# A change to a kernel

A Trainium2 kernel in Tile for eight cores. Each change is traced through the code before it is run; then its result is given, and at the end why.

## The inputs

From the reference program:

~~~python
kernel_name = 'mk_adj_preln_d1_adj_r2_ff9b28'
_drawn_inputs = setup_float32
def setup_float32(seed: int=0):
    np.random.seed(seed)
    _w = jnp.asarray
    def _rec_inputs():
        import jax
        import jax.numpy as jnp
        _gk = jax.random.key(0)
        x = -0.0005963 + 1.001 * jax.random.normal(jax.random.fold_in(_gk, 1), (2048, 256), jnp.float32)
        _w = (1.0 + jnp.arange(2048, dtype=jnp.float32)) ** (-0.5)
        _w = _w / _w.mean()
        _pij = jnp.clip(0.0078125 * _w[:, None] * _w[None, :], 0.0, 1.0)
        _a = jax.random.uniform(jax.random.fold_in(_gk, 2), (2048, 2048)) < _pij
        _af = _a.astype(jnp.float32)
        adj = _af
        return (x, adj)
    x, adj = _rec_inputs()
    def _L0_gnn_setup():
        import jax, jax.numpy as jnp
        import numpy as np
        N = 3072
        D_IN = 256
        D_OUT = 256
        DENSITY = 0.005
        key = jax.random.key(0)
        ks = jax.random.split(key, 12)
        x = jax.random.normal(ks[0], (N, D_IN), dtype=jnp.float32)
        adj_a = (jax.random.uniform(ks[1], (N, N)) < DENSITY).astype(jnp.float32)
        adj_b = (jax.random.uniform(ks[2], (N, N)) < DENSITY).astype(jnp.float32)
        W_sa = jax.random.normal(ks[3], (D_IN, D_OUT), dtype=jnp.float32) * (1.414 / np.sqrt(D_IN + D_OUT))
        a_sa = jax.random.normal(ks[4], (1, 2 * D_OUT), dtype=jnp.float32) * (1.414 / np.sqrt(1 + 2 * D_OUT))
        stdv = 1.0 / np.sqrt(D_OUT)
        W_gcnb = jax.random.uniform(ks[5], (D_IN, D_OUT), minval=-stdv, maxval=stdv, dtype=jnp.float32)
        b_gcnb = jax.random.uniform(ks[6], (D_OUT,), minval=-stdv, maxval=stdv, dtype=jnp.float32)
        s = 1.0 / np.sqrt(2 * D_IN)
        Wa = jax.random.uniform(ks[7], (1, 2 * D_IN), minval=-s, maxval=s, dtype=jnp.float32)
        ba = jax.random.uniform(ks[8], (1,), minval=-s, maxval=s, dtype=jnp.float32)
        Wb = jax.random.uniform(ks[9], (1, 2 * D_IN), minval=-s, maxval=s, dtype=jnp.float32)
        bb = jax.random.uniform(ks[10], (1,), minval=-s, maxval=s, dtype=jnp.float32)
        return {'x': x, 'adj_a': adj_a, 'adj_b': adj_b, 'W_sa': W_sa, 'a_sa': a_sa, 'W_gcnb': W_gcnb, 'b_gcnb': b_gcnb, 'Wa': Wa, 'ba': ba, 'Wb': Wb, 'bb': bb}
    _L0_gnn_all = _L0_gnn_setup()
    _L0_gnn_in = {k: v for k, v in _L0_gnn_all.items() if k in ('W_sa', 'a_sa', 'W_gcnb', 'b_gcnb', 'Wa', 'ba', 'Wb', 'bb')}
    del _L0_gnn_all
    return {'x': x, 'adj': adj, 'L0_gnn_W_sa': _L0_gnn_in['W_sa'], 'L0_gnn_a_sa': _L0_gnn_in['a_sa'], 'L0_gnn_W_gcnb': _L0_gnn_in['W_gcnb'], 'L0_gnn_b_gcnb': _L0_gnn_in['b_gcnb'], 'L0_gnn_Wa': _L0_gnn_in['Wa'], 'L0_gnn_ba': _L0_gnn_in['ba'], 'L0_gnn_Wb': _L0_gnn_in['Wb'], 'L0_gnn_bb': _L0_gnn_in['bb']}
def setup_float32(seed=0):
    import zlib
    import numpy as np
    out = dict(_drawn_inputs(seed))
    spreads = {}
    factors = {'L0_gnn_W_sa': 2.942, 'L0_gnn_a_sa': 8.0, 'L0_gnn_b_gcnb': 23.426, 'L0_gnn_Wa': 4.262}
    for name, (base, spread) in spreads.items():
        noise = np.random.default_rng([zlib.crc32(name.encode()), seed]).standard_normal(out[name].shape)
        drawn = base * np.exp(spread * noise) if base else spread * noise
        out[name] = jnp.asarray(drawn.astype(out[name].dtype))
    for name, factor in factors.items():
        out[name] = (out[name] * factor).astype(out[name].dtype)
    return out
def setup_inputs():
    return {k: jnp.asarray(v).astype(jnp.bfloat16) for k, v in setup_float32(0).items()}
~~~

## The kernel

This version passes the check below.

~~~python
from concourse import mybir
from concourse.masks import make_identity
from concourse.libnrt import logical_to_physical_core_id, PhysicalAddress, get_dma_mask_from_physical
F32 = mybir.dt.float32
BF = mybir.dt.bfloat16
F16 = mybir.dt.float16
OP = mybir.AluOpType
ACT = mybir.ActivationFunctionType
C8 = ("core_a", "core_b", "hbm")
def input_shard_spec():
    return {"x": (C8, None), "adj": (C8, None)}
def kernel(tc, ins, outs):
    nc = tc.nc
    x, adj, out = ins["x"], ins["adj"], outs[0]
    W_sa, a_sa, W_g, b_g = ins["L0_gnn_W_sa"], ins["L0_gnn_a_sa"], ins["L0_gnn_W_gcnb"], ins["L0_gnn_b_gcnb"]
    Wa, ba, Wb, bb = ins["L0_gnn_Wa"], ins["L0_gnn_ba"], ins["L0_gnn_Wb"], ins["L0_gnn_bb"]
    D = 256
    ET_ = mybir.EngineType
    with tc.sbuf_pool(name="sb", bufs=1) as p, tc.psum_pool(name="rot", bufs=4) as rp, \
            tc.psum_pool(name="acc", bufs=1) as accp, \
            tc.manual_schedule(engines={ET_.PE, ET_.DVE, ET_.Activation, ET_.Pool, ET_.SP}):
        xs = p.tile([128, 2, D], BF, name="xs")
        arow = p.tile([1, 512], BF, name="arow")
        rows = p.tile([1, 512 * 2 + 256 + 2], BF, name="rows")
        wsa = p.tile([128, 2, D], BF, name="wsa")
        ad = [p.tile([128, 2, 512], BF, name="ad%d" % k) for k in range(4)]
        wg = p.tile([128, 2, D], BF, name="wg")
        av = adj[:, :].rearrange("(t p) j -> p t j", p=128)
        nc.sync.dma_start(out=xs[:], in_=x[:, :].rearrange("(t p) d -> p t d", p=128))
        nc.scalar.dma_start(out=wsa[:], in_=W_sa[:, :].rearrange("(k p) d -> p k d", p=128))
        nc.sync.dma_start(out=arow[:], in_=a_sa[:, :])
        def load_adj(eng, k):
            eng.dma_start(out=ad[k][:], in_=av[:, :, k * 512:(k + 1) * 512])
        load_adj(nc.scalar, 0)
        load_adj(nc.sync, 1)
        nc.sync.dma_start(out=rows[:, 0:512], in_=Wa[:, :])
        nc.sync.dma_start(out=rows[:, 512:1024], in_=Wb[:, :])
        load_adj(nc.sync, 2)
        nc.sync.dma_start(out=rows[:, 1024:1280], in_=b_g[:].unsqueeze(0))
        nc.sync.dma_start(out=rows[:, 1280:1281], in_=ba[:].unsqueeze(0))
        nc.sync.dma_start(out=rows[:, 1281:1282], in_=bb[:].unsqueeze(0))
        epst = p.tile([128, 1], F32, name="epst")
        nc.vector.memset(epst[:], 1e-5)
        sq = p.tile([128, 4], F32, name="sq")
        nc.scalar.activation(sq[:, 2:3], epst[:], ACT.Sqrt)
        ones = p.tile([128, 256], BF, name="ones")
        nc.vector.memset(ones[:], 1.0)
        ident = p.tile([128, 128], BF, name="ident")
        make_identity(nc, ident[:])
        lneps = p.tile([128, 1], F32, name="lneps")
        nc.vector.memset(lneps[:], -11.512925464970229)
        oall = p.tile([128, 2, 8, 256], BF, name="oall")
        hall = [p.tile([128, 8, D], BF, name="hall%d" % t) for t in range(2)]
        wall = [p.tile([128, 8, D + 2], BF, name="wall%d" % t) for t in range(2)]
        srall = p.tile([128, 8, 4], F32, name="srall")
        y = p.tile([128, 2, D], BF, name="y")
        AH = accp.tile([128, 2, 256], F32, name="AH")
        EH = [accp.tile([128, D + 2], F32, name="EH%d" % i) for i in range(2)]
        PB = accp.tile([128, 2, D], F32, name="PB")
        def bank(shape, dt, name):
            return rp.tile(shape, dt, name=name, tag="rot")
        def warm(n):
            for _ in range(n):
                nc.tensor.matmul(PB[:, 0, :], ones[:, 0:128], ones[:], start=True, stop=True)
        st = p.tile([128, 2, 6], F32, name="st")
        mv = p.tile([128, 2, 2], F32, name="mv")
        rstd = p.tile([128, 2], F32, name="rstd")
        g = p.tile([128, 2, D], BF, name="g")
        h = [p.tile([128, D], BF, name="h%d" % t) for t in range(2)]
        nc.vector.bn_stats(st[:, 0, :], xs[:, 0, :])
        nc.vector.bn_aggr(mv[:, 0, :], st[:, 0, :])
        nc.scalar.activation(sq[:, 0:1], mv[:, 0, 1:2], ACT.Sqrt, bias=epst[:])
        nc.vector.bn_stats(st[:, 1, :], xs[:, 1, :])
        nc.vector.tensor_scalar(g[:, 0, :], xs[:, 0, :], mv[:, 0, 0:1], 0.0, op0=OP.subtract, op1=OP.max)
        nc.vector.reciprocal(rstd[:, 0:1], sq[:, 0:1])
        nc.vector.bn_aggr(mv[:, 1, :], st[:, 1, :])
        nc.vector.tensor_scalar_mul(h[0][:], g[:, 0, :], rstd[:, 0:1])
        warm(10)
        pac = bank([128, 2, 2], F32, "pac")
        for ko in range(2):
            for s_ in range(2):
                nc.tensor.matmul(pac[:, ko, s_:s_ + 1], arow[0:1, s_ * 256 + ko * 128:s_ * 256 + (ko + 1) * 128], ones[0:1, 0:1], start=True, stop=True)
        acol = p.tile([128, 2, 2], BF, name="acol")
        nc.scalar.copy(acol[:], pac[:])
        wsaT = p.tile([128, 2, D], BF, name="wsaT")
        pw = bank([128, 2, D], BF, "pw")
        for k in range(2):
            for ko in range(2):
                nc.tensor.transpose(pw[:, ko, k * 128:(k + 1) * 128], wsa[:, k, ko * 128:(ko + 1) * 128], ident[:])
        nc.scalar.activation(sq[:, 1:2], mv[:, 1, 1:2], ACT.Sqrt, bias=epst[:])
        nc.scalar.copy(wsaT[:], pw[:])
        nc.scalar.activation(sq[:, 3:4], sq[:, 2:3], ACT.Exp)
        nc.vector.tensor_scalar(g[:, 1, :], xs[:, 1, :], mv[:, 1, 0:1], 0.0, op0=OP.subtract, op1=OP.max)
        nc.vector.reciprocal(rstd[:, 1:2], sq[:, 1:2])
        nc.vector.tensor_scalar_mul(h[1][:], g[:, 1, :], rstd[:, 1:2])
        hw = [p.tile([128, D + 2], BF, name="hw%d" % t) for t in range(2)]
        for t in range(2):
            nc.gpsimd.memset(hw[t][:, D:D + 2], 1.0)
        adT = p.tile([128, 2, 8, 256], BF, name="adT")
        Q = p.tile([128, 2, 8, 256], BF, name="Q")
        pts = {}
        def adj_t(k):
            pt = bank([128, 2, 2, 256], BF, "pt")
            for r in range(2):
                for t in range(2):
                    for ih in range(2):
                        c = (r * 2 + t) * 128
                        nc.tensor.transpose(pt[:, t, r, ih * 128:(ih + 1) * 128], ad[k][:, ih, c:c + 128], ident[:])
            pts[k] = pt
        def adj_evac(k, on_act):
            sl = adT[:, :, 2 * k:2 * k + 2, :]
            (nc.scalar.copy if on_act else nc.vector.tensor_copy)(sl, pts[k][:])
        def adj_mask(k):
            nc.vector.tensor_scalar(Q[:, :, 2 * k:2 * k + 2, :], adT[:, :, 2 * k:2 * k + 2, :], 0.0, None, op0=OP.not_equal)
        hT = p.tile([128, 2, 256], BF, name="hT")
        ph = bank([128, 2, 256], BF, "ph")
        def h_transpose(t):
            for k in range(2):
                nc.tensor.transpose(ph[:, k, t * 128:(t + 1) * 128], h[t][:, k * 128:(k + 1) * 128], ident[:])
        pwl = bank([128, 2, 2], F32, "pwl")
        warm(2)
        h_transpose(0)
        warm(1)
        h_transpose(1)
        for k in range(2):
            for ko in range(2):
                nc.tensor.matmul(pwl[:, k, :], wsaT[:, ko, k * 128:(k + 1) * 128], acol[:, ko, :], start=(ko == 0), stop=(ko == 1))
        wc = p.tile([128, 2, 2], BF, name="wc")
        nc.vector.tensor_copy(hT[:], ph[:])
        nc.vector.tensor_copy(wc[:], pwl[:])
        adj_t(0)
        prow = bank([128, 2, 2], F32, "prow")
        for t in range(2):
            for k in range(2):
                nc.tensor.matmul(prow[:, t, :], hT[:, k, t * 128:(t + 1) * 128], wc[:, k, :], start=(k == 0), stop=(k == 1))
        wl = p.tile([128, 2, 128], BF, name="wl")
        nc.vector.tensor_copy(wl[:], wc[:, :, 0:1].to_broadcast([128, 2, 128]))
        sr = p.tile([128, 4], F32, name="sr")
        nc.vector.tensor_scalar_mul(sr[:, 0:2], prow[:, :, 1], 100.0 / 99.0)
        nc.vector.tensor_scalar_mul(sr[:, 2:4], prow[:, :, 1], 1.0 / 99.0)
        nc.vector.memset(ad[3][0:1, 0, 0:1], 0.0)
        load_adj(nc.sync, 3)
        psl = bank([128, 256], F32, "psl")
        for k in range(2):
            nc.tensor.matmul(psl[:], wl[:, k, :], hT[:, k, :], start=(k == 0), stop=(k == 1))
        SL = p.tile([128, 256], F16, name="SL")
        nc.vector.tensor_copy(SL[:], psl[:])
        adj_evac(0, True)
        adj_t(1)
        adj_evac(1, True)
        slown = p.tile([128, 2], F32, name="slown")
        nc.scalar.copy(slown[:], prow[:, :, 0])
        pg = bank([128, 8], F32, "pg")
        for n, base in enumerate((0, 512)):
            for q in range(4):
                nc.tensor.matmul(pg[:, n * 4 + q:n * 4 + q + 1], rows[0:1, base + q * 128:base + (q + 1) * 128], ones[0:1, 0:1], start=True, stop=True)
        pgv = pg[:].rearrange("p (n h k) -> p h k n", n=2, h=2)
        wcol = p.tile([128, 2, 2, 2], BF, name="wcol")
        nc.scalar.copy(wcol[:], pgv)
        phw = bank([128, 2, D], F32, "phw")
        for t in range(2):
            for k in range(2):
                nc.tensor.matmul(phw[:, t, :], hT[:, k, t * 128:(t + 1) * 128], wsa[:, k, :], start=(t == 0 and k == 0), stop=(t == 1 and k == 1))
        for t in range(2):
            nc.scalar.copy(hw[t][:, 0:D], phw[:, t, :])
        adj_t(2)
        with tc.collective(replica_groups=[list(range(8))], shared_outs=[srall[:], hall[0][:], hall[1][:], wall[0][:], wall[1][:], oall[:]], sems=7) as cc:
            s = cc.sems
            def gather(dst, src, sem):
                inc = cc.remote_dma_broadcast_einops(dst[:], src[:], remote_sem=sem, repeat="R p f -> S p R f")
                cc.wait_inc(sem, inc, acquire=[dst[:]])
            gather(hall[0], h[0], s[1])
            gather(srall, sr, s[0])
            gather(hall[1], h[1], s[2])
            gather(wall[0], hw[0], s[5])
            gather(wall[1], hw[1], s[6])
            M = p.tile([128, 2, 8, 256], F16, name="M")
            X = p.tile([128, 2, 8, 256], BF, name="X")
            ET = p.tile([128, 2, 8, 256], BF, name="ET")
            def m_part(ts, rs):
                for t in ts:
                    for r in rs:
                        nc.vector.tensor_scalar(M[:, t, r, :], SL[:], srall[:, r, t:t + 1], srall[:, r, 2 + t:3 + t], op0=OP.add, op1=OP.max)
            def sel(a, ts, rs):
                return a[:, ts[0]:ts[-1] + 1, rs[0]:rs[-1] + 1, :]
            def x_part(ts, rs):
                nc.scalar.activation(sel(X, ts, rs), sel(M, ts, rs), ACT.Exp, scale=-0.99)
            def tt_part(eng, ts, rs):
                eng.tensor_tensor(sel(ET, ts, rs), sel(X, ts, rs), sel(Q, ts, rs), op=OP.mult)
            def a_part(t, rs, start=False, stop=False):
                for r in rs:
                    for k in range(2):
                        nc.tensor.matmul(AH[:, k, :], hall[t][:, r, k * 128:(k + 1) * 128], adT[:, t, r, :],
                                         start=(start and r == rs[0] and k == 0), stop=(stop and r == rs[-1] and k == 1))
            def e_part(ih, t, rs, start=False, stop=False):
                for r in rs:
                    nc.tensor.matmul(EH[ih][:], ET[:, t, r, ih * 128:(ih + 1) * 128], wall[t][:, r, :],
                                     start=(start and r == rs[0]), stop=(stop and r == rs[-1]))
            xh = p.tile([128, 2, D], F32, name="xh")
            nc.gpsimd.tensor_scalar_add(xh[:], xs[:], 0.5)
            m_part([0], range(0, 3))
            x_part([0], range(0, 3))
            adj_evac(2, False)
            adj_mask(0)
            m_part([0], range(3, 6))
            x_part([0], range(3, 6))
            adj_mask(1)
            nc.vector.memset(wg[0:1, 0, 0:1], 0.0)
            nc.sync.dma_start(out=wg[:], in_=W_g[:, :].rearrange("(k p) d -> p k d", p=128))
            tt_part(nc.vector, [0], range(0, 3))
            adj_mask(2)
            tt_part(nc.gpsimd, [0], range(3, 6))
            m_part([1], range(0, 3))
            a_part(0, range(0, 6), start=True)
            for ih in range(2):
                nc.tensor.matmul(PB[:, ih, :], ones[0:1, 0:128], rows[:, 1024:1280], start=(ih == 0), stop=False)
            prow2 = bank([128, 2, 2], F32, "prow2")
            for t in range(2):
                nc.tensor.matmul(prow2[:, t, :], ones[0:1, 0:128], rows[0:1, 1280:1282], start=(t == 0), stop=False)
            for t in range(2):
                for k in range(2):
                    nc.tensor.matmul(prow2[:, t, :], hT[:, k, t * 128:(t + 1) * 128], wcol[:, 1, k, :], start=False, stop=(t == 1 and k == 1))
            gown = p.tile([128, 2, 2], F32, name="gown")
            nc.scalar.copy(gown[:], prow2[:])
            eps = p.tile([128, 2], F32, name="eps")
            nc.scalar.activation(eps[:], slown[:], ACT.Exp, scale=0.01, bias=lneps[:])
            a_part(1, range(0, 6))
            adj_t(3)
            adj_evac(3, True)
            x_part([1], range(0, 3))
            m_part([1], range(3, 6))
            x_part([1], range(3, 6))
            tt_part(nc.gpsimd, [1], range(0, 3))
            m_part([0, 1], range(6, 8))
            adj_mask(3)
            tt_part(nc.vector, [1], range(3, 6))
            e_part(0, 0, range(0, 3), start=True)
            e_part(1, 0, range(0, 3), start=True)
            a_part(0, range(6, 8))
            a_part(1, range(6, 8), stop=True)
            AHs = p.tile([128, 2, 256], BF, name="AHs")
            nc.scalar.copy(AHs[:], AH[:])
            x_part([0, 1], range(6, 8))
            tt_part(nc.vector, [0, 1], range(6, 8))
            e_part(0, 0, range(3, 6))
            e_part(1, 0, range(3, 6))
            e_part(0, 1, range(0, 3))
            e_part(1, 1, range(0, 3))
            PG = bank([128, 2, 2], F32, "PG")
            for ih in range(2):
                for k in range(2):
                    nc.tensor.matmul(PG[:, ih, :], AHs[:, k, ih * 128:(ih + 1) * 128], wcol[:, 0, k, :], start=(ih == 0 and k == 0), stop=(ih == 1 and k == 1))
            for ih in range(2):
                for k in range(2):
                    nc.tensor.matmul(PB[:, ih, :], AHs[:, k, ih * 128:(ih + 1) * 128], wg[:, k, :], start=False, stop=(ih == 1 and k == 1))
            e_part(0, 1, range(3, 6))
            e_part(0, 0, range(6, 8))
            e_part(0, 1, range(6, 8), stop=True)
            e_part(1, 1, range(3, 6))
            e_part(1, 0, range(6, 8))
            e_part(1, 1, range(6, 8), stop=True)
            gl = p.tile([128, 2, 2], F32, name="gl")
            gt = p.tile([128, 2, 2], F32, name="gt")
            gate = p.tile([128, 2, 2], F32, name="gate")
            z1 = p.tile([128, 2, D], F32, name="z1")
            nc.vector.tensor_tensor(gl[:], PG[:], gown[:], op=OP.add)
            nc.scalar.activation(gt[:], gl[:], ACT.Tanh, scale=0.5)
            nc.vector.tensor_scalar(gate[:], gt[:], 0.5, 0.5, op0=OP.mult, op1=OP.add)
            for ih in range(2):
                nc.scalar.activation(z1[:, ih, :], PB[:, ih, :], ACT.Copy, scale=gate[:, ih, 1:2])
            den = p.tile([128, 2, 4], F32, name="den")
            z = p.tile([128, 2, D], F32, name="z")
            th = p.tile([128, 2, D], F32, name="th")
            for ih in range(2):
                nc.vector.tensor_tensor(den[:, ih, 0:1], EH[ih][:, D:D + 1], eps[:, ih:ih + 1], op=OP.add)
                nc.vector.reciprocal(den[:, ih, 1:2], den[:, ih, 0:1])
                nc.vector.tensor_tensor(den[:, ih, 2:3], den[:, ih, 1:2], gate[:, ih, 0:1], op=OP.mult)
                nc.vector.scalar_tensor_tensor(z[:, ih, :], EH[ih][:, 0:D], den[:, ih, 2:3], z1[:, ih, :], op0=OP.mult, op1=OP.add)
                nc.scalar.activation(th[:, ih, :], z[:, ih, :], ACT.Tanh, scale=0.5)
                nc.vector.scalar_tensor_tensor(y[:, ih, :], th[:, ih, :], 0.5, xh[:, ih, :], op0=OP.mult, op1=OP.add)
            ov = out[:, :].rearrange("(r t p) d -> p t r d", r=8, t=2)
            for arm in tc.SwitchCoreId([mybir.EngineType.Pool, mybir.EngineType.SP], n=128):
                rank = arm.logical % 8
                pd = logical_to_physical_core_id(arm.logical - rank, arm.node_id_4, trn_type="TRN2")
                dst = PhysicalAddress.from_phys(pd, node_id=arm.node_id_4)
                mask = get_dma_mask_from_physical(arm.pa.phys, pd)
                for ih in range(2):
                    if rank:
                        cc.remote_dma(oall[:, ih, rank], y[:, ih], remote_sem=s[3 + ih], pid=dst.pnc, routing_id=dst.rid, dma_engine_mask=mask)
                if rank == 0:
                    for ih in range(2):
                        tot = sum(bin(get_dma_mask_from_physical(logical_to_physical_core_id(arm.logical + r, arm.node_id_4, trn_type="TRN2"), pd)).count("1") for r in range(1, 8))
                        cc.wait_inc(s[3 + ih], tot, acquire=[oall[:, ih]])
                        nc.sync.dma_start(out=ov[:, ih, 1:8], in_=oall[:, ih, 1:8])
            for ih in range(2):
                nc.scalar.dma_start(out=ov[:, ih, 0], in_=y[:, ih])
~~~

## The check

Each version is built for the chip and then run in the instruction-level simulator with its race detector on. The run must end, and the outputs must be finite and agree with the reference within bounds. A version can fail by a data race, a semaphore race, a deadlock, NaN or inf, wrong values, a read of memory that it has not written, or a refusal by the build. The simulator fills memory that was never written with NaN and refuses most reads of bytes that still belong to an earlier tile. Tile gives a tile its slot at its first write; tiles of one tag take their slots in the order in which the code first writes them, while other ready work may be reordered; a deadlock over slots is found when the kernel is built.

## Change 1, to the kernel above

~~~diff
--- before.py
+++ after.py
@@ -21,24 +21,27 @@
             tc.manual_schedule(engines={ET_.PE, ET_.DVE, ET_.Activation, ET_.Pool, ET_.SP}):
         xs = p.tile([128, 2, D], BF, name="xs")
         arow = p.tile([1, 512], BF, name="arow")
-        rows = p.tile([1, 512 * 2 + 256 + 2], BF, name="rows")
+        rows = p.tile([1, 512 * 2], BF, name="rows")
+        brow = p.tile([1, D + 2], BF, name="brow")
         wsa = p.tile([128, 2, D], BF, name="wsa")
         ad = [p.tile([128, 2, 512], BF, name="ad%d" % k) for k in range(4)]
-        wg = p.tile([128, 2, D], BF, name="wg")
+        wg = p.tile([128, 2, D + 2], BF, name="wg")
         av = adj[:, :].rearrange("(t p) j -> p t j", p=128)
+        def load_adj(eng, k):
+            eng.dma_start(out=ad[k][:], in_=av[:, :, k * 512:(k + 1) * 512])
         nc.sync.dma_start(out=xs[:], in_=x[:, :].rearrange("(t p) d -> p t d", p=128))
         nc.scalar.dma_start(out=wsa[:], in_=W_sa[:, :].rearrange("(k p) d -> p k d", p=128))
         nc.sync.dma_start(out=arow[:], in_=a_sa[:, :])
-        def load_adj(eng, k):
-            eng.dma_start(out=ad[k][:], in_=av[:, :, k * 512:(k + 1) * 512])
         load_adj(nc.scalar, 0)
         load_adj(nc.sync, 1)
+        nc.sync.dma_start(out=wg[:, :, 0:D], in_=W_g[:, :].rearrange("(k p) d -> p k d", p=128))
         nc.sync.dma_start(out=rows[:, 0:512], in_=Wa[:, :])
         nc.sync.dma_start(out=rows[:, 512:1024], in_=Wb[:, :])
         load_adj(nc.sync, 2)
-        nc.sync.dma_start(out=rows[:, 1024:1280], in_=b_g[:].unsqueeze(0))
-        nc.sync.dma_start(out=rows[:, 1280:1281], in_=ba[:].unsqueeze(0))
-        nc.sync.dma_start(out=rows[:, 1281:1282], in_=bb[:].unsqueeze(0))
+        load_adj(nc.sync, 3)
+        nc.sync.dma_start(out=brow[:, 0:D], in_=b_g[:].unsqueeze(0))
+        nc.sync.dma_start(out=brow[:, D:D + 1], in_=ba[:].unsqueeze(0))
+        nc.sync.dma_start(out=brow[:, D + 1:D + 2], in_=bb[:].unsqueeze(0))
         epst = p.tile([128, 1], F32, name="epst")
         nc.vector.memset(epst[:], 1e-5)
         sq = p.tile([128, 4], F32, name="sq")
@@ -50,18 +53,21 @@
         lneps = p.tile([128, 1], F32, name="lneps")
         nc.vector.memset(lneps[:], -11.512925464970229)
         oall = p.tile([128, 2, 8, 256], BF, name="oall")
-        hall = [p.tile([128, 8, D], BF, name="hall%d" % t) for t in range(2)]
+        gall = [p.tile([128, 8, D + 2], BF, name="gall%d" % t) for t in range(2)]
         wall = [p.tile([128, 8, D + 2], BF, name="wall%d" % t) for t in range(2)]
         srall = p.tile([128, 8, 4], F32, name="srall")
         y = p.tile([128, 2, D], BF, name="y")
-        AH = accp.tile([128, 2, 256], F32, name="AH")
+        gw = [p.tile([128, D + 2], BF, name="gw%d" % t) for t in range(2)]
+        hw = [p.tile([128, D + 2], BF, name="hw%d" % t) for t in range(2)]
+        for t in range(2):
+            nc.gpsimd.memset(hw[t][:, D:D + 2], 1.0)
+        PA = [accp.tile([128, D + 2], F32, name="PA%d" % i) for i in range(2)]
         EH = [accp.tile([128, D + 2], F32, name="EH%d" % i) for i in range(2)]
-        PB = accp.tile([128, 2, D], F32, name="PB")
         def bank(shape, dt, name):
             return rp.tile(shape, dt, name=name, tag="rot")
         def warm(n):
             for _ in range(n):
-                nc.tensor.matmul(PB[:, 0, :], ones[:, 0:128], ones[:], start=True, stop=True)
+                nc.tensor.matmul(PA[0][:, 0:256], ones[:, 0:128], ones[:], start=True, stop=True)
         st = p.tile([128, 2, 6], F32, name="st")
         mv = p.tile([128, 2, 2], F32, name="mv")
         rstd = p.tile([128, 2], F32, name="rstd")
@@ -76,12 +82,12 @@
         nc.vector.bn_aggr(mv[:, 1, :], st[:, 1, :])
         nc.vector.tensor_scalar_mul(h[0][:], g[:, 0, :], rstd[:, 0:1])
         warm(10)
-        pac = bank([128, 2, 2], F32, "pac")
+        pac = EH[0][:, 0:4].rearrange("p (k s) -> p k s", k=2)
         for ko in range(2):
             for s_ in range(2):
                 nc.tensor.matmul(pac[:, ko, s_:s_ + 1], arow[0:1, s_ * 256 + ko * 128:s_ * 256 + (ko + 1) * 128], ones[0:1, 0:1], start=True, stop=True)
         acol = p.tile([128, 2, 2], BF, name="acol")
-        nc.scalar.copy(acol[:], pac[:])
+        nc.scalar.copy(acol[:], pac)
         wsaT = p.tile([128, 2, D], BF, name="wsaT")
         pw = bank([128, 2, D], BF, "pw")
         for k in range(2):
@@ -93,9 +99,6 @@
         nc.vector.tensor_scalar(g[:, 1, :], xs[:, 1, :], mv[:, 1, 0:1], 0.0, op0=OP.subtract, op1=OP.max)
         nc.vector.reciprocal(rstd[:, 1:2], sq[:, 1:2])
         nc.vector.tensor_scalar_mul(h[1][:], g[:, 1, :], rstd[:, 1:2])
-        hw = [p.tile([128, D + 2], BF, name="hw%d" % t) for t in range(2)]
-        for t in range(2):
-            nc.gpsimd.memset(hw[t][:, D:D + 2], 1.0)
         adT = p.tile([128, 2, 8, 256], BF, name="adT")
         Q = p.tile([128, 2, 8, 256], BF, name="Q")
         pts = {}
@@ -112,162 +115,139 @@
             (nc.scalar.copy if on_act else nc.vector.tensor_copy)(sl, pts[k][:])
         def adj_mask(k):
             nc.vector.tensor_scalar(Q[:, :, 2 * k:2 * k + 2, :], adT[:, :, 2 * k:2 * k + 2, :], 0.0, None, op0=OP.not_equal)
-        hT = p.tile([128, 2, 256], BF, name="hT")
-        ph = bank([128, 2, 256], BF, "ph")
+        hT = p.tile([128, 2, 2, 128], BF, name="hT")
+        wc = p.tile([128, 2, 4], BF, name="wc")
+        pg = EH[0][:, 8:16]
+        pgv = pg.rearrange("p (n h k) -> p h k n", n=2, h=2)
+        pwl = EH[1][:, 0:4].rearrange("p (k s) -> p k s", k=2)
+        prow = PA[1][:, 0:8].rearrange("p (t n) -> p t n", t=2)
+        warm(2)
         def h_transpose(t):
+            ph = bank([128, 2, 128], BF, "ph")
             for k in range(2):
-                nc.tensor.transpose(ph[:, k, t * 128:(t + 1) * 128], h[t][:, k * 128:(k + 1) * 128], ident[:])
-        pwl = bank([128, 2, 2], F32, "pwl")
-        warm(2)
+                nc.tensor.transpose(ph[:, k, :], h[t][:, k * 128:(k + 1) * 128], ident[:])
+            nc.vector.tensor_copy(hT[:, t], ph[:])
         h_transpose(0)
         warm(1)
-        h_transpose(1)
         for k in range(2):
             for ko in range(2):
                 nc.tensor.matmul(pwl[:, k, :], wsaT[:, ko, k * 128:(k + 1) * 128], acol[:, ko, :], start=(ko == 0), stop=(ko == 1))
-        wc = p.tile([128, 2, 2], BF, name="wc")
-        nc.vector.tensor_copy(hT[:], ph[:])
-        nc.vector.tensor_copy(wc[:], pwl[:])
+        h_transpose(1)
+        nc.vector.tensor_copy(wc[:, :, 0:2], pwl)
+        for n, base in enumerate((0, 512)):
+            for q in range(4):
+                nc.tensor.matmul(pg[:, n * 4 + q:n * 4 + q + 1], rows[0:1, base + q * 128:base + (q + 1) * 128], ones[0:1, 0:1], start=True, stop=True)
+        nc.vector.tensor_copy(wg[:, :, D:D + 2], pgv[:, 0])
+        nc.vector.tensor_copy(wc[:, :, 2:4], pgv[:, 1])
         adj_t(0)
-        prow = bank([128, 2, 2], F32, "prow")
-        for t in range(2):
+        pgw = []
+        for t in range(2):
+            t_ = bank([128, D + 2], F32, "pgw%d" % t)
             for k in range(2):
-                nc.tensor.matmul(prow[:, t, :], hT[:, k, t * 128:(t + 1) * 128], wc[:, k, :], start=(k == 0), stop=(k == 1))
-        wl = p.tile([128, 2, 128], BF, name="wl")
-        nc.vector.tensor_copy(wl[:], wc[:, :, 0:1].to_broadcast([128, 2, 128]))
+                nc.tensor.matmul(t_[:], hT[:, t, k, :], wg[:, k, :], start=(k == 0), stop=(k == 1))
+            pgw.append(t_)
+            if t == 0:
+                for t2 in range(2):
+                    for k in range(2):
+                        nc.tensor.matmul(prow[:, t2, :], hT[:, t2, k, :], wc[:, k, :], start=(t2 == 0 and k == 0), stop=(t2 == 1 and k == 1))
+        for t in range(2):
+            nc.scalar.copy(gw[t][:], pgw[t][:])
         sr = p.tile([128, 4], F32, name="sr")
         nc.vector.tensor_scalar_mul(sr[:, 0:2], prow[:, :, 1], 100.0 / 99.0)
         nc.vector.tensor_scalar_mul(sr[:, 2:4], prow[:, :, 1], 1.0 / 99.0)
-        nc.vector.memset(ad[3][0:1, 0, 0:1], 0.0)
-        load_adj(nc.sync, 3)
-        psl = bank([128, 256], F32, "psl")
-        for k in range(2):
-            nc.tensor.matmul(psl[:], wl[:, k, :], hT[:, k, :], start=(k == 0), stop=(k == 1))
+        wl = p.tile([128, 2, 128], BF, name="wl")
+        nc.vector.tensor_copy(wl[:], wc[:, :, 0:1].to_broadcast([128, 2, 128]))
+        own = p.tile([128, 2, 4], F32, name="own")
+        nc.vector.tensor_copy(own[:], prow)
+        psl = bank([128, 2, 128], F32, "psl")
+        for t in range(2):
+            for k in range(2):
+                nc.tensor.matmul(psl[:, t, :], wl[:, k, :], hT[:, t, k, :], start=(t == 0 and k == 0), stop=(t == 1 and k == 1))
         SL = p.tile([128, 256], F16, name="SL")
-        nc.vector.tensor_copy(SL[:], psl[:])
+        nc.vector.tensor_copy(SL[:], psl[:].rearrange("p t i -> p (t i)"))
         adj_evac(0, True)
         adj_t(1)
-        adj_evac(1, True)
-        slown = p.tile([128, 2], F32, name="slown")
-        nc.scalar.copy(slown[:], prow[:, :, 0])
-        pg = bank([128, 8], F32, "pg")
-        for n, base in enumerate((0, 512)):
-            for q in range(4):
-                nc.tensor.matmul(pg[:, n * 4 + q:n * 4 + q + 1], rows[0:1, base + q * 128:base + (q + 1) * 128], ones[0:1, 0:1], start=True, stop=True)
-        pgv = pg[:].rearrange("p (n h k) -> p h k n", n=2, h=2)
-        wcol = p.tile([128, 2, 2, 2], BF, name="wcol")
-        nc.scalar.copy(wcol[:], pgv)
-        phw = bank([128, 2, D], F32, "phw")
-        for t in range(2):
-            for k in range(2):
-                nc.tensor.matmul(phw[:, t, :], hT[:, k, t * 128:(t + 1) * 128], wsa[:, k, :], start=(t == 0 and k == 0), stop=(t == 1 and k == 1))
-        for t in range(2):
-            nc.scalar.copy(hw[t][:, 0:D], phw[:, t, :])
-        adj_t(2)
-        with tc.collective(replica_groups=[list(range(8))], shared_outs=[srall[:], hall[0][:], hall[1][:], wall[0][:], wall[1][:], oall[:]], sems=7) as cc:
+        with tc.collective(replica_groups=[list(range(8))], shared_outs=[srall[:], gall[0][:], gall[1][:], wall[0][:], wall[1][:], oall[:]], sems=7) as cc:
             s = cc.sems
             def gather(dst, src, sem):
                 inc = cc.remote_dma_broadcast_einops(dst[:], src[:], remote_sem=sem, repeat="R p f -> S p R f")
                 cc.wait_inc(sem, inc, acquire=[dst[:]])
-            gather(hall[0], h[0], s[1])
             gather(srall, sr, s[0])
-            gather(hall[1], h[1], s[2])
+            gather(gall[0], gw[0], s[1])
+            gather(gall[1], gw[1], s[2])
             gather(wall[0], hw[0], s[5])
             gather(wall[1], hw[1], s[6])
+            xh = p.tile([128, 2, D], F32, name="xh")
+            nc.gpsimd.tensor_scalar_add(xh[:], xs[:], 0.5)
             M = p.tile([128, 2, 8, 256], F16, name="M")
             X = p.tile([128, 2, 8, 256], BF, name="X")
             ET = p.tile([128, 2, 8, 256], BF, name="ET")
-            def m_part(ts, rs):
-                for t in ts:
-                    for r in rs:
-                        nc.vector.tensor_scalar(M[:, t, r, :], SL[:], srall[:, r, t:t + 1], srall[:, r, 2 + t:3 + t], op0=OP.add, op1=OP.max)
-            def sel(a, ts, rs):
-                return a[:, ts[0]:ts[-1] + 1, rs[0]:rs[-1] + 1, :]
-            def x_part(ts, rs):
-                nc.scalar.activation(sel(X, ts, rs), sel(M, ts, rs), ACT.Exp, scale=-0.99)
-            def tt_part(eng, ts, rs):
-                eng.tensor_tensor(sel(ET, ts, rs), sel(X, ts, rs), sel(Q, ts, rs), op=OP.mult)
-            def a_part(t, rs, start=False, stop=False):
+            def m_part(t, rs):
                 for r in rs:
-                    for k in range(2):
-                        nc.tensor.matmul(AH[:, k, :], hall[t][:, r, k * 128:(k + 1) * 128], adT[:, t, r, :],
-                                         start=(start and r == rs[0] and k == 0), stop=(stop and r == rs[-1] and k == 1))
+                    nc.vector.tensor_scalar(M[:, t, r, :], SL[:], srall[:, r, t:t + 1], srall[:, r, 2 + t:3 + t], op0=OP.add, op1=OP.max)
+            def x_part(t, rs):
+                gs = slice(rs[0], rs[-1] + 1)
+                nc.scalar.activation(X[:, t, gs, :], M[:, t, gs, :], ACT.Exp, scale=-0.99)
+            def tt_part(eng, t, rs):
+                gs = slice(rs[0], rs[-1] + 1)
+                eng.tensor_tensor(ET[:, t, gs, :], X[:, t, gs, :], Q[:, t, gs, :], op=OP.mult)
+            def a_part(t, rs, stop=False):
+                for r in rs:
+                    for ih in range(2):
+                        nc.tensor.matmul(PA[ih][:], adT[:, t, r, ih * 128:(ih + 1) * 128], gall[t][:, r, :],
+                                         start=False, stop=(stop and r == rs[-1]))
             def e_part(ih, t, rs, start=False, stop=False):
                 for r in rs:
                     nc.tensor.matmul(EH[ih][:], ET[:, t, r, ih * 128:(ih + 1) * 128], wall[t][:, r, :],
                                      start=(start and r == rs[0]), stop=(stop and r == rs[-1]))
-            xh = p.tile([128, 2, D], F32, name="xh")
-            nc.gpsimd.tensor_scalar_add(xh[:], xs[:], 0.5)
-            m_part([0], range(0, 3))
-            x_part([0], range(0, 3))
-            adj_evac(2, False)
-            adj_mask(0)
-            m_part([0], range(3, 6))
-            x_part([0], range(3, 6))
-            adj_mask(1)
-            nc.vector.memset(wg[0:1, 0, 0:1], 0.0)
-            nc.sync.dma_start(out=wg[:], in_=W_g[:, :].rearrange("(k p) d -> p k d", p=128))
-            tt_part(nc.vector, [0], range(0, 3))
-            adj_mask(2)
-            tt_part(nc.gpsimd, [0], range(3, 6))
-            m_part([1], range(0, 3))
-            a_part(0, range(0, 6), start=True)
-            for ih in range(2):
-                nc.tensor.matmul(PB[:, ih, :], ones[0:1, 0:128], rows[:, 1024:1280], start=(ih == 0), stop=False)
-            prow2 = bank([128, 2, 2], F32, "prow2")
-            for t in range(2):
-                nc.tensor.matmul(prow2[:, t, :], ones[0:1, 0:128], rows[0:1, 1280:1282], start=(t == 0), stop=False)
+            G0, G1 = range(0, 4), range(4, 8)
+            adj_t(2)
+            phw = bank([128, 2, D], F32, "phw")
             for t in range(2):
                 for k in range(2):
-                    nc.tensor.matmul(prow2[:, t, :], hT[:, k, t * 128:(t + 1) * 128], wcol[:, 1, k, :], start=False, stop=(t == 1 and k == 1))
-            gown = p.tile([128, 2, 2], F32, name="gown")
-            nc.scalar.copy(gown[:], prow2[:])
+                    nc.tensor.matmul(phw[:, t, :], hT[:, t, k, :], wsa[:, k, :], start=(t == 0 and k == 0), stop=(t == 1 and k == 1))
+            for ih in range(2):
+                nc.tensor.matmul(PA[ih][:], ones[0:1, 0:128], brow[:], start=True, stop=False)
+            adj_t(3)
+            adj_evac(1, False)
+            adj_evac(2, True)
+            m_part(0, G0)
+            adj_mask(0)
+            x_part(0, G0)
+            adj_evac(3, False)
+            m_part(0, G1)
+            for t in range(2):
+                nc.scalar.copy(hw[t][:, 0:D], phw[:, t, :])
+            x_part(0, G1)
             eps = p.tile([128, 2], F32, name="eps")
-            nc.scalar.activation(eps[:], slown[:], ACT.Exp, scale=0.01, bias=lneps[:])
-            a_part(1, range(0, 6))
-            adj_t(3)
-            adj_evac(3, True)
-            x_part([1], range(0, 3))
-            m_part([1], range(3, 6))
-            x_part([1], range(3, 6))
-            tt_part(nc.gpsimd, [1], range(0, 3))
-            m_part([0, 1], range(6, 8))
+            nc.scalar.activation(eps[:], own[:, :, 0], ACT.Exp, scale=0.01, bias=lneps[:])
+            adj_mask(1)
+            tt_part(nc.vector, 0, G0)
+            adj_mask(2)
             adj_mask(3)
-            tt_part(nc.vector, [1], range(3, 6))
-            e_part(0, 0, range(0, 3), start=True)
-            e_part(1, 0, range(0, 3), start=True)
-            a_part(0, range(6, 8))
-            a_part(1, range(6, 8), stop=True)
-            AHs = p.tile([128, 2, 256], BF, name="AHs")
-            nc.scalar.copy(AHs[:], AH[:])
-            x_part([0, 1], range(6, 8))
-            tt_part(nc.vector, [0, 1], range(6, 8))
-            e_part(0, 0, range(3, 6))
-            e_part(1, 0, range(3, 6))
-            e_part(0, 1, range(0, 3))
-            e_part(1, 1, range(0, 3))
-            PG = bank([128, 2, 2], F32, "PG")
-            for ih in range(2):
-                for k in range(2):
-                    nc.tensor.matmul(PG[:, ih, :], AHs[:, k, ih * 128:(ih + 1) * 128], wcol[:, 0, k, :], start=(ih == 0 and k == 0), stop=(ih == 1 and k == 1))
-            for ih in range(2):
-                for k in range(2):
-                    nc.tensor.matmul(PB[:, ih, :], AHs[:, k, ih * 128:(ih + 1) * 128], wg[:, k, :], start=False, stop=(ih == 1 and k == 1))
-            e_part(0, 1, range(3, 6))
-            e_part(0, 0, range(6, 8))
-            e_part(0, 1, range(6, 8), stop=True)
-            e_part(1, 1, range(3, 6))
-            e_part(1, 0, range(6, 8))
-            e_part(1, 1, range(6, 8), stop=True)
+            m_part(1, G0)
+            x_part(1, G0)
+            tt_part(nc.gpsimd, 0, G1)
+            m_part(1, G1)
+            x_part(1, G1)
+            tt_part(nc.vector, 1, G0)
+            tt_part(nc.vector, 1, G1)
+            a_part(0, range(8))
+            a_part(1, range(8), stop=True)
+            e_part(0, 0, range(8), start=True)
             gl = p.tile([128, 2, 2], F32, name="gl")
             gt = p.tile([128, 2, 2], F32, name="gt")
             gate = p.tile([128, 2, 2], F32, name="gate")
             z1 = p.tile([128, 2, D], F32, name="z1")
-            nc.vector.tensor_tensor(gl[:], PG[:], gown[:], op=OP.add)
+            for ih in range(2):
+                nc.vector.tensor_tensor(gl[:, ih, :], PA[ih][:, D:D + 2], own[:, ih, 2:4], op=OP.add)
             nc.scalar.activation(gt[:], gl[:], ACT.Tanh, scale=0.5)
             nc.vector.tensor_scalar(gate[:], gt[:], 0.5, 0.5, op0=OP.mult, op1=OP.add)
             for ih in range(2):
-                nc.scalar.activation(z1[:, ih, :], PB[:, ih, :], ACT.Copy, scale=gate[:, ih, 1:2])
+                nc.scalar.activation(z1[:, ih, :], PA[ih][:, 0:D], ACT.Copy, scale=gate[:, ih, 1:2])
+            e_part(0, 1, range(8), stop=True)
+            e_part(1, 0, range(8), start=True)
+            e_part(1, 1, range(8), stop=True)
             den = p.tile([128, 2, 4], F32, name="den")
             z = p.tile([128, 2, D], F32, name="z")
             th = p.tile([128, 2, D], F32, name="th")
~~~

### Trace

**Step 1. The hunks, in order.**
- Hunk 1: `rows` shrinks to 1024 columns. New `brow` [1, 258] takes `b_g`, `ba`, `bb`. `wg` becomes [128, 2, 258]. The `wg` and `ad[3]` loads move to the start, and both marker memsets go.
- Hunk 2: `gall` [128, 8, 258] replaces `hall`. `gw` is new, and `hw` with its memsets moves up. `PA0`, `PA1` replace `AH`, `PB`. `warm` targets `PA[0]`.
- Hunk 3: `pac` becomes a view of `EH[0]`.
- Hunk 4: the old `hw` declaration is removed.
- Hunk 5: `hT` becomes [128, t, k, 128]. `pg`, `pwl`, `prow` become views of `EH[0]`, `EH[1]`, `PA[1]`. `pgw` and `own` are new. The gathers change source, `phw` and the `hw` copies move inside the collective, and the tail is regrouped by G0 and G1.

**Step 2. PSUM capacity and the rot tag.**
The acc pool holds `PA0`, `PA1`, `EH0`, `EH1`, each 258 × 4 = 1032 bytes, so one bank each. With four rot banks that is eight.

First writes under the tag run: pw, ph(0), ph(1), pt0, pgw0, pgw1, psl, pt1, pt2, phw, pt3. Can a slot wait for a reader that stands behind it?
- pgw0 needs one of pw, the two ph tiles and pt0 released; pw is read by `nc.scalar.copy(wsaT[:], pw[:])`, earlier.
- pgw1 and psl need slots released in the same way; the two ph tiles are read by `nc.vector.tensor_copy(hT[:, t], ph[:])`, earlier.
- pt1 needs one of pt0, pgw0, pgw1 and psl released; pt0 is read by `adj_evac(0, True)`, which stands just before `adj_t(1)`.
- pt2 and phw need slots released in the same way; pgw0 and pgw1 are read by the `gw` copies.
- pt3 needs one too; psl is read by the `SL` copy.

Every release is written ahead of the claim, and none of those readers waits on a gather. No slot cycle appears.

**Step 3. Views inside accumulator banks.**
Does a `start=True` in `EH[0]` destroy a value still wanted? `pac` uses columns 0 to 3 and `pg` columns 8 to 15. The Trainium skill's PSUM page says such a start clears written bits over the bank, not data. Each of these matmuls is a complete group, so no partial sum is lost. `pac` is read by ACT into `acol`, and the same tensor lets the dependency tracking keep PE and ACT apart in the bank.

In `prow`, (t2=0, k=0) starts. (t2=1, k=0) finds its bits cleared and overwrites, and (1, 1) accumulates. `pgw1` in between lies in another bank. `prow` is read by the two `sr` lines and by `own` before `nc.tensor.matmul(PA[ih][:], ones[0:1, 0:128], brow[:], start=True, stop=False)` rewrites `PA[1]`. That write follows those reads in the trace, so it waits. Later `a_part` matmuls have `start=False` onto set bits and accumulate over all 258 columns.

**Step 4. The gate algebra.**
`pgv` has axes p, h, k, n. `pgv[:, 0]` is [128, 2, 2] and goes to `wg[:, :, D:D + 2]`; `pgv[:, 1]` goes to `wc[:, :, 2:4]`. Before, `wcol[:, 0]` multiplied the aggregated features and `wcol[:, 1]` the core's own. The same split remains: `PA[:, D:D+2]` gathers adj·(h·first half) plus `ba`, `bb` from `brow`, and `own[:, ih, 2:4]` carries the second half. Bias enters once. By linearity adj·(h·W_g) equals the former (adj·h)·W_g up to rounding.

The orientation in `a_part` holds too: `adT[:, t, r, ih*128:...]` has j on partitions and yields i on the output partitions, with 258 moving columns, below 512.

**Step 5. The early loads.**
`wg[:, :, 0:D]` is loaded by DMA and columns 256 and 257 by DVE, both before the first `pgw` matmul. `brow` is filled by three DMAs, 256 + 1 + 1 = 258 columns. `ad[3]` is loaded whole before `adj_t(3)`. All bytes have writers ahead of their readers.

**Step 6. Sources of the five gathers.**
Who has written each source when its gather is called?
- `gather(srall, sr, s[0])`: columns 0:2 and 2:4 of `sr` are written above.
- `gather(gall[0], gw[0], s[1])` and `gather(gall[1], gw[1], s[2])`: `nc.scalar.copy(gw[t][:], pgw[t][:])` writes all 258 columns above.
- `gather(wall[0], hw[0], s[5])` and `gather(wall[1], hw[1], s[6])`: the calls read `src[:]`, all 258 columns of `hw[t]`.

Writers of `hw[t]` above those calls: only `nc.gpsimd.memset(hw[t][:, D:D + 2], 1.0)`, columns 256 and 257. The earlier code had `nc.scalar.copy(hw[t][:, 0:D], phw[:, t, :])` ahead of the collective; the diff deletes it there. It now stands after `m_part(0, G1)`, well below the gathers. Even the `phw` matmuls are below them, after `adj_t(2)`.

**Step 7. Could the later copy still be ordered first?**
Dependencies follow the order of the trace. With the gather's read traced first, the later ACT write is a write after read, so it waits for the send rather than feeding it. Nothing printed makes the broadcast wait for `phw`. The body of `remote_dma_broadcast_einops` is not printed, but `src[:]` is handed over at the call and `cc.wait_inc` follows at once, before any later line.

For t=0 and t=1 alike, the send therefore carries 256 of 258 columns per partition that no instruction has written. `hw` is a bufs=1 tile with its own name, so no earlier data of the right value lies there. The memset gives the tile its slot, so allocation does not block the read.

**Step 8. What follows from that read.**
The simulator fills these bytes with NaN. `wall[t][:, r, 0:256]` would receive them for every r, `e_part` would multiply them into `EH[ih][:, 0:D]`, and `z`, `th` and `y` would be NaN. The denominator column D comes from the memset ones and stays finite. The first event is the DMA's read of unwritten `hw`; the NaN is its consequence.

**Step 9. Remaining places.**
Could the reversed order cause a hang? The ACT copy into `hw` waits only for the local send, which needs the memset, and no wait closes a cycle. Semaphores s[0] to s[6] are each used for one purpose, seven in all. GpSimd operands `xh`, `xs`, `ET`, `X`, `Q` are all in SBUF. `adj_evac` and `adj_mask` precede each `tt_part` on its range: masks 0 and 1 before G0, masks 2 and 3 before G1.

**Step 10. Weighing.**
One fault is certain on every schedule: the `wall` gathers read `hw[t][:, 0:256]` before its only writer. The forecast is a failure for reading memory never written. The nearest alternative is that the same fault is reported as NaN further on.

Verdict before the run: it reads memory that it has not written, or goes out of bounds (chance of passing: 3 in 100).

### Result

The version read memory that it had not written, or went out of bounds.

~~~text
concourse.bass_interp.WorkerFailure: Worker process crashed during simulation: 1 (exit code 1), 2 (exit code 1), 3 (exit code 1), 6 (exit code 1), 7 (exit code 1), 8 (exit code 1)
Worker 1 raised RuntimeError: Attempt to read data for sbuf tensor hw0_150 (id: 30) accessed memory that's partially uninitialized
(The other workers' errors are in this exception's `raised`, and on stderr.)
~~~

## Trying a fix

Steps 6 and 7 found this fault. The message's `hw0_150` is `hw[0]`, partially uninitialized because only columns 256 and 257 of 258 are written when its `wall` gather reads it. `hw[1]` has the same slip, so both gathers move below the `phw` copies.

~~~diff
--- before.py
+++ after.py
@@ -176,6 +176,4 @@
             gather(gall[0], gw[0], s[1])
             gather(gall[1], gw[1], s[2])
-            gather(wall[0], hw[0], s[5])
-            gather(wall[1], hw[1], s[6])
             xh = p.tile([128, 2, D], F32, name="xh")
             nc.gpsimd.tensor_scalar_add(xh[:], xs[:], 0.5)
@@ -219,4 +217,6 @@
             for t in range(2):
                 nc.scalar.copy(hw[t][:, 0:D], phw[:, t, :])
+            gather(wall[0], hw[0], s[5])
+            gather(wall[1], hw[1], s[6])
             x_part(0, G1)
             eps = p.tile([128, 2], F32, name="eps")
~~~

Both broadcasts now follow the writers of all 258 columns and precede every `e_part` that reads `wall`. The copies wait behind `x_part(0, G0)`, which needs only `srall`, sent earlier by every core, so no cycle across cores appears. Tiles, slots and semaphore counts stay the same. The remaining risk is a fault the crash hid, such as a value error from the shared PSUM banks or the regrouped gate algebra; neither shows in the code. Chance of passing: 85 in 100.

The patched version passed the check.

The run confirms that both `wall` gathers, below the `hw` copies, remove the unwritten read, and that nothing it hid fails the check; the patched version was not run on a chip. The fault is cured. Moving `phw` and the copies above the collective should also do, untested. The forecast's "needs only `srall`" is false: `x_part(0, G0)` reads `M`, built also from `SL`.

## Why change 1 failed

The rule is the check's own: no read of memory not yet written. A read traced above a write is not fed by it. The passing kernel was protected because its `hw` copies stood ahead of `tc.collective`. A chip would likely be harmed (not run): leftover SBUF contents in 256 columns would be broadcast into every core's `wall` and multiplied into `EH`.

The trace in hindsight. The forecast was right, by the right cause. Step 6 decided it, by finding that only two columns had a writer above the gathers; step 7 put the order of send and copy correctly.

Step 1 places the removal of both marker memsets in hunk 1; hunk 5 removes them.

Step 3 has one false statement: "`pgw1` in between lies in another bank". All four `prow` matmuls run together inside the `t == 0` trip, after the `pgw0` matmuls; `pgw1` follows them, so nothing lies between.

Step 9 has another: the `hw` copy "waits only for the local send". It also reads `phw`, so it waits for those matmuls on PE as well. No cycle follows from that.

The printed error of worker 1 shows that the unwritten read was reported there before any NaN in the output. The patched version's pass bears out that the order of the two `wall` gathers against the copies was the fault.

To carry over. When a read of a tile, such as a broadcast or gather, is moved up, or its source's producer is moved down, list everything that it reads and find a writer above the read for each part; a memset of a few tail columns does not cover the rest.
